# A change to a kernel

A Trainium2 kernel in raw Bass. Each change is traced through the code before it is run; then its result is given, and at the end why.

## The inputs

From the reference program:

~~~python
kernel_name = 'mk_macaron_d1_jaxref_r8_d94de5'
~~~

The reference program's inputs, by name, type and shape:

~~~text
L0_attn_x: float32 [4, 512, 128]
L0_attn_W_attn: float32 [384, 128]
L0_attn_b_attn: float32 [384]
L0_attn_W_proj: float32 [128, 128]
L0_attn_b_proj: float32 [128]
L0_ffn_wqkv: float32 [2, 128, 1536]
L0_ffn_q_scale: float32 [2, 64]
L0_ffn_k_scale: float32 [2, 64]
L0_ffn_wo: float32 [2, 512, 128]
L0_ffn_ln_g: float32 [2, 128]
L0_ffn_ln_b: float32 [2, 128]
L0_ffn_w1: float32 [2, 128, 682]
L0_ffn_b1: float32 [2, 682]
L0_ffn_w2: float32 [2, 341, 128]
L0_ffn_b2: float32 [2, 128]
~~~

## The kernel

This version passes the check below. Parts that the changes do not touch are left out, as marked.

~~~python
import math
import concourse.bass as bass
from concourse import mybir
from contextlib import ExitStack
import numpy as np
BATCH, SEQ, DIM = 4, 512, 128
HEADS, DH, WIN = 8, 64, 64
INNER = HEADS * DH
LAYERS = 2
HID = int(DIM * 4 * 2 / 3)
TILES = SEQ // 128
HB = [114, 114, HID - 228]
HO = [0, 114, 228]
# ... lines 14 to 23 left out
V_B1, V_B2, V_G, V_B, V_Q, V_V, V_P, V_O = 0, 12, 14, 16, 18, 20, 21, 22
def b1_column(l, a, m):
    return V_B1 + 4 * m + 2 * l + a
# ... lines 27 to 63 left out
def macaron(nc, x, W_attn, b_attn, W_proj, b_proj, wqkv, q_scale, k_scale, wo, ln_g, ln_b,
            w1, b1, w2, b2, cst, out):
    F, BF = mybir.dt.float32, mybir.dt.bfloat16
    FR = mybir.dt.float32r
    ALU, ACT, AX = mybir.AluOpType, mybir.ActivationFunctionType, mybir.AxisListType.X
    ctx = ExitStack()
    with ctx:
        def sb(name, shape, dt=F):
            return ctx.enter_context(nc.sbuf_tensor(name, shape, dt))
        def sem(name):
            return ctx.enter_context(nc.semaphore(name))
        PS = ctx.enter_context(nc.psum_tensor("PS", [128, 8, 512], F))
# ... lines 76 to 80 left out
        C = sb("C", [128, C_KEPT])
        ident, centre, mean = C[:, 0:128], C[:, 128:256], C[:, 256:384]
        cb = sb("cb", [128, 5, 128], BF)
        identb, mask_start, mask_inner, mask_qk, mask_kq = (cb[:, i, :] for i in range(5))
        cc = sb("cc", [128, 2])
        xT = sb("xT", [128, BATCH, SEQ])
        yT = sb("yT", [128, BATCH, SEQ + 2])
        zT = sb("zT", [128, BATCH, SEQ + 2])
# ... lines 89 to 92 left out
        w1_s = sb("w1_s", [128, LAYERS, 2 * HID])
        w2_s = sb("w2_s", [128, LAYERS, 3, DIM])
        vecs = sb("vecs", [128, 23])
# ... lines 96 to 100 left out
        hn = sb("hn", [128, SEQ])
        hc = sb("hc", [128, SEQ])
        nsq = sb("nsq", [128, BATCH, SEQ])
        rstd = sb("rstd", [128, BATCH, SEQ])
# ... lines 105 to 134 left out
        u_s = carve(3, SEQ)
# ... lines 136 to 164 left out
        otok = arena[:, beyond:beyond + BATCH * SEQ].rearrange("p (b n) -> p b n", b=BATCH)
# ... lines 166 to 195 left out
        v_ready = sem("v_ready")
# ... lines 197 to 200 left out
        qn_done = sem("qn_done")
# ... lines 202 to 213 left out
        exp_done = sem("exp_done")
# ... lines 215 to 217 left out
        pta_done = sem("pta_done")
        ptd_done = sem("ptd_done")
# ... lines 220 to 222 left out
        z_done = sem("z_done")
        vm_done = [sem(f"vm_done{i}") for i in range(2)]
        cen_done = sem("cen_done")
        hc_done = sem("hc_done")
        csq_done = sem("csq_done")
        var_done = sem("var_done")
        lnr_done = sem("lnr_done")
        rstd_done = sem("rstd_done")
        hn_done = sem("hn_done")
        g_done = sem("g_done")
        gl_done = sem("gl_done")
        a_done = sem("a_done")
        u_done = sem("u_done")
        w2_done = sem("w2_done")
        y_ready = sem("y_ready")
        x_ready = sem("x_ready")
        out_ps = sem("out_ps")
        out_sb = sem("out_sb")
        stored = sem("stored")
# ... lines 242 to 244 left out
        m_vp = sem("m_vp")
        m_f = sem("m_f")
# ... lines 247 to 273 left out
        def y_after(L, b):
            return (L + 1 + L // 2) * 4 + b + 1
        def tile(L, b, j, back):
            while j < back:
                if isinstance(b, int) and b == 0:
                    if L % 2 == 0:
                        return None
                    L, b = L - 1, BATCH
                b, back = b - 1, back - 4
            return L, b, j - back
# ... lines 284 to 289 stand in the diff
        def late(t, n):
            return not isinstance(t[1], int) or num(t) >= n
        def num(t):
            L, b, j = t
            return 16 * L + 4 * b + j
# ... lines 295 to 301 left out
        CENTRE_BANK, VARIANCE_BANK = (3, 4, 5, 6), (0, 1, 2, 7)
# ... lines 303 to 378 left out
        def _(sp):
# ... lines 380 to 385 left out
            for dst, src in load_rest:
                sp.dma_start(dst, src).then_inc(rest_loaded, 16)
            def stack_max(n):
                b, g = n // 4, n % 4
                sp.wait_ge(m_m4, n + 1)
# ... lines 391 to 393 left out
            def stack_parts(b):
                k = b % 2
                sp.wait_ge(zeroed, 2 + min(b, 1))
                if b >= 2:
                    sp.wait_ge(m_st, 24 * (b - 1))
                for i, done in enumerate((m_p1, m_p2, m_p3)):
                    sp.wait_ge(done, b + 1)
                    for j in range(3):
                        r, s = slice(3 * i + j, 72, 9), slice(3 * j + i, 72, 9)
                        sp.dma_start(kstb[k][s, :, :], partb[:, i, 1, :]).then_inc(m_stk, 16)
                        sp.dma_start(qstb[k][r, :, :], partb[:, i, 0, :]).then_inc(m_stk, 16)
            def window_values(n):
                j = n % 4
                sp.wait_ge(v_ready, n + 1)
                if n >= 2:
                    sp.wait_ge(pv_done, n - 1)
                sp.dma_start(vm[0:64, j % 2, :], v_s[0:64, j, :]).then_inc(vm_done[j % 2], 16)
                sp.dma_start(vm[64:128, j % 2, :], v_s[64:128, (j + 3) % 4, :]).then_inc(vm_done[j % 2], 16)
            sp.wait_ge(zeroed, 1)
# ... lines 413 to 419 left out
                stack_max(n)
            sp.wait_ge(m_pv, 4 * BATCH - 4)
            for l in range(LAYERS):
                sp.dma_start(wq_in[:, l, :], wqkv[l]).then_inc(w_again, 16)
# ... lines 424 to 435 stand in the diff
            def q_product(t):
                (L, b, j), n = t, num(t)
                pe.wait_ge(h_ready, n + 1)
                if isinstance(b, int) and n in (0, 16, 32):
# ... lines 440 to 442 left out
                if not (isinstance(b, int) and n == 0):
                    pe.wait_ge(qn_done, n)
                    pe.wait_ge(v_ready, n)
                split_product(qk_ps[:, 0:512], L, j, 0)
            def split_product(out, L, j, c):
                hi, lo = (h_in[:, j % 2, i, :].bitcast(FR) for i in range(2))
                w_hi, w_lo = (w[:, L % 2, 512 * c:512 * c + 512].bitcast(FR) for w in (wqkv_s, wq_low))
                mm(out, hi, w_hi, start=True, stop=False)
                mm(out, hi, w_lo, start=False, stop=False)
# ... lines 452 to 456 left out
            def qk_transposes(t):
                (L, b, j), n = t, num(t)
                pe.wait_ge(qr_done, n + 1)
                pe.wait_ge(kr_done, n + 1)
                if isinstance(b, int) and n in (0, 32):
                    pe.wait_ge(hn_done, L // 2 * SECOND_NORM + 4)
                if not (isinstance(b, int) and n < 2):
                    pe.wait_ge(pta_done, n - 1)
                    pe.wait_ge(ptd_done, n - 1)
                for i in range(8):
                    last = tr(tr_ps[:, i * 128:(i + 1) * 128], qr[:, i * 128:(i + 1) * 128], ident)
                last.then_inc(qktr_done, 1)
            def scores(t):
# ... lines 470 to 480 left out
                for c in range(2):
                    for h in range(4 * c, 4 * c + 4):
# ... lines 483 to 485 left out
                        step = (1 - 2 * k) * 512 + 64
# ... lines 487 to 491 left out
            def p_transposes(t, newer, behind):
                n = num(t)
                pe.wait_ge(pn_done, n + 1)
                if newer is not None:
                    m = num(newer)
                    pe.wait_ge(qzhi_done, m + 1)
                    pe.wait_ge(qzlo_done, m + 1)
                    pe.wait_ge(kt_done, m + 1)
                if t[2] == 1 and behind is not None:
                    pe.wait_ge(y_ready, y_after(behind[0], behind[1]))
                for h in range(HEADS):
                    last = tr(tr_ps[:, h * 128:(h + 1) * 128], p_s[:, t[2] % 2, h, :], ident)
                last.then_inc(pttr_done, 1)
            def pv(t):
                (L, b, j), n = t, num(t)
                pe.wait_ge(pta_done, n + 1)
                pe.wait_ge(ptd_done, n + 1)
                pe.wait_ge(v_ready, n + 1)
                pe.wait_ge(vm_done[j % 2], 32 * windows(t, 0))
                if not (isinstance(b, int) and n == 0):
                    pe.wait_ge(z_done, n)
                for w in range(2):
                    for h in range(HEADS):
                        r, c = 64 * (h % 2), (h // 2) * 128 + 64 * w
                        val = v_s[:, j, :] if w else vm[:, j % 2, :]
                        last = mm(o_ps[r:r + 64, c:c + 64], val[:, h * 64:(h + 1) * 64],
                                  pT[:, h, 64 * w:64 * w + 64], start=True, stop=True)
                last.then_inc(pv_done, 1)
            def project(t):
                L, n = t[0], num(t)
                pe.wait_ge(oev_done, n + 1)
                for k in range(4):
                    last = mm(o_ps[:, 0:128], wo_s[:, L % 2, k, :], oT[:, k, :], start=k == 0, stop=k == 3)
                last.then_inc(wo_done, 1)
            def mlp_centre(t):
                L, b, _ = t
# ... lines 528 to 533 left out
            def mlp(t, newest, live):
                L, b, _ = t
# ... lines 536 to 538 left out
                for m in range(3):
# ... lines 540 to 544 left out
                    mm(g_ps[m][0:HB[m]], w1_s[:, l, o:o + HB[m]], hn[:, :], start=True,
                       stop=True).then_inc(g_done, 1)
                for m in range(3):
                    if m == 0:
                        pe.wait_ge(v_ready, newest + 1)
                    if m == 1:
                        pe.wait_ge(qn_done, newest + 1)
                    mm(a_ps[m][0:HB[m]], w1_s[:, l, HO[m]:HO[m] + HB[m]], hn[:, :], start=True,
                       stop=True).then_inc(a_done, 1)
                for evicted in (qzhi_done, qzlo_done, kt_done):
                    pe.wait_ge(evicted, newest if live else newest + 1)
                for m in range(3):
                    pe.wait_ge(u_done, 3 * nq + m + 1)
                    last = mm(PS[:, 5, :], w2_s[0:HB[m], l, m, :], u_s[0:HB[m], m, :],
                              start=m == 0, stop=m == 2)
                last.then_inc(w2_done, 1)
            def step(L, b, j, live=True):
                t0, t1, t2, t3, t4 = stages(L, b, j, live)
                mlp_due = t4 is not None and j == 3
                if t2 is not None:
                    scores(t2)
                if t4 is not None:
                    project(t4)
                if t3 is not None:
                    p_transposes(t3, t2, tile(L, b, j, 5) if j == 0 else None)
                if t0 is not None:
                    q_product(t0)
                if mlp_due:
                    mlp_centre(t4)
                if t0 is not None:
                    kv_products(t0)
                if mlp_due:
                    mlp_variance(t4)
                if t1 is not None:
                    qk_transposes(t1)
                if mlp_due:
                    pe.wait_ge(lnr_done, norm_index(t4[0], t4[1]) + 1)
                if t3 is not None:
# ... lines 583 to 593 stand in the diff
                    pe.wait_ge(*freed(*USES[i - 1]))
            def slot(what, n):
                bank, b, g = bank_of(what, n), n // 4, n % 4
                if (what, n) in USES:
                    bank7(what, n)
                if what == "centre":
                    pe.wait_ge(x_ready, 5 + n)
                    mm(bank, centre, xT[:, n, :], start=True, stop=True).then_inc(cen_done, 1)
                if what == "variance":
                    pe.wait_ge(csq_done, mid_norm(n) + 1)
                    mm(bank, mean, nsq[:, 0, :], start=True, stop=True).then_inc(var_done, 1)
                if what == "q":
                    pe.wait_ge(hn_done, mid_norm(n) + 1)
                    mm(bank, wqkT[:, 0, :], hn[:, :], start=True, stop=True).then_inc(m_qk, 1)
                if what == "k":
                    mm(bank, wqkT[:, 1, :], hn[:, :], start=True, stop=True).then_inc(m_qk, 1)
# ... lines 610 to 614 left out
                if what == "max":
                    pe.wait_ge(m_max, 10 * (n + 1))
                    tr(bank[0:16, 0:128], mx[:, g, :], ident).then_inc(m_t, 1)
                if what == "pv":
                    pe.wait_ge(m_causal, 2 * (n + 1))
                    pe.wait_ge(m_vp, b + 1)
# ... lines 621 to 638 left out
                if what == "project":
                    mm(bank, wpT[:, :], yaT[:, :], start=True, stop=True).then_inc(m_pr, 1)
            def s_unit(n, i):
# ... lines 642 to 646 left out
                for col, h, qt in s_units(n)[i]:
                    w = 128 * (qt + 1)
                    mm(PS[:, 5 + u % 2, col:col + w], qstb[k][0:72, h, 128 * qt:128 * qt + 128],
                       kstb[k][0:72, h, 0:w], start=col == 0, stop=False)
                first, gap, count = ((384, 0, 1), (256, 128, 2), (384, 0, 1), (256, 128, 2), (128, 256, 2))[i]
                own = PS[:, 5 + u % 2, first:first + 128]
                own = bass.AP(own.tensor, own.offset, [list(own.ap[0]), [gap, count], [1, 128]])
                last = mm(own, identb, mask_qk.rearrange("p (o n) -> p o n", o=1).broadcast_to((128, count, 128)),
                          start=False, stop=True)
                last.then_inc(m_s, 1)
            def st_unit(n, i):
                k = (n // 8) % 2
                if i == 0 and n % 2 == 0:
                    pe.wait_ge(max_stacked[n // 2 % 4], 48 * (n // 8 + 1))
                if n:
                    pe.wait_ge(m_exp, 3 * (n - 1) + i + 1)
                for bank, col, h, kt in st_units(n)[i]:
                    w = SEQ - 128 * kt
# ... lines 665 to 685 stand in the diff
                        base = block_no * SECOND_NORM
                        if L % 2 == 0 and j == 0:
                            pe.wait_ge(lnr_done, base + 3)
                        step(L, 0, j)
                        if L == 0 and j == 0:
                            weights()
                        if L == 0 and j == 1:
                            pe.wait_ge(folded, 1)
                            pe.wait_ge(masks_done, 1)
                            pe.wait_ge(rest_loaded, 16 * len(load_rest))
                    if L == 0:
                        pe.wait_ge(scaled, 2)
# ... lines 698 to 706 stand in the diff
            def norm_mean(b, base):
                pe.wait_ge(csq_done, base + b + 1)
                mm(PS[:, VARIANCE_BANK[b], :], mean, nsq[:, b, :], start=True, stop=True).then_inc(var_done, 1)
            def small_vectors():
                pe.wait_ge(rows_loaded, 16 * len(load_rows))
                pe.wait_ge(lnr_done, 4)
                tr(PS[:, 2, 0:22], rows[:, :], ident[0:22, 0:22]).then_inc(vecs_ps, 1)
            def weights():
                pe.wait_ge(w1_loaded, 16 * len(load_w1))
                for i in range(4):
                    last = tr(PS[:, 7, i * 128:(i + 1) * 128], wa[:, i, :], ident)
                last.then_inc(w_ps, 1)
                pe.wait_ge(vecs_done, 1)
                pe.wait_ge(hn_done, 1)
# ... lines 721 to 727 left out
                mm(PS[:, 3, 12:13], wpT[:, :], vecs[:, V_V:V_V + 1], start=True, stop=True).then_inc(
# ... lines 729 to 742 left out
            pe.wait_ge(x_ready, 8)
            for r in range(ROUNDS):
                work = slots(r)
                for kind, i in ROUND:
                    if kind == "scores" and r < PAIRS:
# ... lines 748 to 750 left out
                    if kind == "slot" and work[i] is not None:
                        slot(*work[i])
            slot(*TAIL[0])
            for b in range(3):
                norm_centre(b, 9)
            slot(*TAIL[1])
            for b in range(3):
                norm_mean(b, SECOND_NORM)
            slot(*TAIL[2])
            slot(*TAIL[3])
# ... lines 761 to 767 stand in the diff
            nc.scalar.preload_act_table_set("natural_log_exp_and_others")
            for dst, src, b in load_x[1::2]:
                act.dma_start(dst, src).then_inc(x_loaded[b], 16)
            def scale_w1():
                act.wait_ge(bias_ps, 1)
                for l in range(LAYERS):
                    A(w1_s[:, l, :], w1_s[:, l, :], ACT.Copy, scale=vecs[:, V_G + l:V_G + l + 1]).then_inc(
                        scaled, 1)
            def squares(t):
                n = num(t)
# ... lines 778 to 780 left out
                A(sq, qk_ps, ACT.Square).then_inc(sq_done, 1)
            def v_evict(t):
# ... lines 783 to 787 left out
                A(v_s[:, t[2], :], v_ps, ACT.Copy).then_inc(v_ready, 1)
            def norms_of_heads(t):
                n = num(t)
                act.wait_ge(ssc_done, n + 1)
                A(nrm[:, 2, :], nrm[:, 1, :], ACT.Ln, scale=65536.0).then_inc(lnq_done, 1)
                act.wait_ge(lnq_done, n + 1)
                if not isinstance(t[1], int) or n:
                    act.wait_ge(qn_done, n)
                A(rn, nrm[:, 2, :], ACT.Exp, scale=-0.5).then_inc(r_done, 1)
            def q_upper(t):
                n = num(t)
                act.wait_ge(qktr_done, n + 1)
                if isinstance(t[1], int) and n == 0:
                    act.wait_ge(zeroed, 1)
                else:
                    act.wait_ge(sc_done, n)
                A(qz[64:128, 1::2, :], tr_ps[64:128, 0:512].rearrange("p (h n) -> p h n", h=4),
                  ACT.Copy).then_inc(qzhi_done, 1)
            def k_evict(t):
                n = num(t)
                act.wait_ge(qktr_done, n + 1)
                if late(t, 1):
                    act.wait_ge(sc_done, n)
                A(kT[:, t[2] % 2, :, :], tr_ps[:, 512:1024].rearrange("p (h n) -> p h n", h=4),
                  ACT.Copy).then_inc(kt_done, 1)
            def softmax(t, heads):
                (L, b, j), n = t, num(t)
                k = j % 2
                act.wait_ge(max_done if heads[0] else maxlo_done, n + 1)
                if heads[0] == 0 and (not isinstance(b, int) or n >= 2):
                    act.wait_ge(pttr_done, n - 1)
                    act.wait_ge(rden_done, n - 1)
                for h in heads:
                    last = A(p_s[:, k, h, :], sc_ps[:, h * 128:(h + 1) * 128], ACT.Exp,
                             bias=nmax[:, k, h:h + 1], accum_out=den[:, k, h:h + 1])
                if heads[-1] == HEADS - 1:
                    last.then_inc(exp_done, 1)
            def pt_evict(t):
                n = num(t)
                act.wait_ge(pttr_done, n + 1)
                if not isinstance(t[1], int) or n:
                    act.wait_ge(pv_done, n)
                A(pT[:, 0:4, :], tr_ps[:, 0:512].rearrange("p (h n) -> p h n", h=4),
                  ACT.Copy).then_inc(pta_done, 1)
            def o_evict(t):
                n = num(t)
                act.wait_ge(pv_done, n + 1)
                if not isinstance(t[1], int) or n:
                    act.wait_ge(wo_done, n)
                A(oT, o_ps.rearrange("p (k n) -> p k n", k=4), ACT.Copy).then_inc(oev_done, 1)
# ... lines 838 to 856 left out
            def mlp(t):
                L, b, _ = t
                nq = 4 * L + b
                for m in range(3):
# ... lines 861 to 863 left out
                    A(u_s[0:HB[m], m, :], PS[0:HB[m], (3, 4, 7)[m], :], ACT.Gelu,
                      bias=vecs[0:HB[m], b1_column(L % 2, 1, m):b1_column(L % 2, 1, m) + 1]).then_inc(gl_done, 1)
                nc.scalar.preload_act_table_set("natural_log_exp_and_others")
            def step(L, b, j, live=True):
                t0, t1, t2, t3, t4 = stages(L, b, j, live)
# ... lines 869 to 892 left out
            def slot(what, n):
                bank = bank_of(what, n)
                if what == "centre":
# ... lines 896 to 898 left out
                    A(hc[:, :], bank, ACT.Copy).then_inc(m_hc, 1)
                    act.wait_ge(m_hc, n + 1)
                    A(nsq[:, 0, :], hc[:, :], ACT.Square).then_inc(csq_done, 1)
# ... lines 902 to 904 left out
                if what == "v":
# ... lines 906 to 910 left out
                    A(v_heads(n % 2)[:, :, :, 0:HD], bank.rearrange("p (t h d) -> p t h d", t=TILES, h=NH),
                      ACT.Copy).then_inc(m_vp, 1)
                if what == "k":
                    act.wait_ge(m_f, 2 * n + 2)
                    if n:
                        act.wait_ge(m_stk, STACKED * n)
                    A(partb[:, 0, :, :], qkf, ACT.Copy).then_inc(m_p1, 1)
                if what == "pv":
                    act.wait_ge(m_pv, n + 1)
                    A(osb, bank, ACT.Copy).then_inc(m_osb, 1)
                if what == "y":
                    act.wait_ge(m_ytt, n + 1)
                    A(yaT, bank, ACT.Copy).then_inc(m_ya, 1)
            def second_part(b):
                act.wait_ge(m_r1, b + 1)
                A(partb[:, 1, :, :], qkf, ACT.Copy).then_inc(m_p2, 1)
            def exp_unit(n, i):
# ... lines 928 to 930 left out
                    act.wait_ge(m_pv, (n - 3) // 2 + 1)
                if i < 2:
                    A(pe_s[:, k + i, 0:1024], PS[:, 2 * i:2 * i + 2, :].rearrange("p a n -> p (a n)"),
                      ACT.Exp).then_inc(m_exp, 1)
# ... lines 935 to 951 stand in the diff
                        step(L, 0, j)
                        if L == 0 and j == 1:
                            scale_w1()
# ... lines 955 to 963 stand in the diff
                    norm_square(b, 0)
                if b:
                    block_deviations(0, [b - 1])
            layers(0)
            for r in range(ROUNDS):
                work = slots(r)
                for i in range(3):
                    if LAG <= r < PAIRS + LAG:
                        exp_unit(r - LAG, i)
                    if work[i] is not None:
                        slot(*work[i])
                if r in (4, 10, 18):
                    second_part(r // 8 + 1)
            slot(*TAIL[0])
            for b in range(3):
                norm_square(b, SECOND_NORM)
            slot(*TAIL[2])
            block_deviations(SECOND_NORM, range(3))
# ... lines 982 to 988 stand in the diff
            def low_part(t):
                (L, b, j), n = t, num(t)
                dve.wait_ge(hi_done, n + 1)
                V.tensor_tensor(h_in[:, j % 2, 1, :].bitcast(FR), yT[:, b, 128 * j:128 * j + 128],
                                h_in[:, j % 2, 0, :], ALU.subtract).then_inc(h_ready, 1)
            def sum_squares(t):
                n = num(t)
# ... lines 996 to 1001 left out
            def normalise(t):
                n, k = num(t), t[2] % 2
# ... lines 1004 to 1007 left out
                V.tensor_tensor(qn.rearrange("p (g d) -> p g d", d=DH),
                                qk_ps.rearrange("p (g d) -> p g d", d=DH),
                                rn.rearrange("p (g o) -> p g o", o=1).broadcast_to((128, 16, DH)),
                                ALU.mult).then_inc(qn_done, 1)
            def rotate(t):
                (L, b, j), n = t, num(t)
                k = j % 2
                dve.wait_ge(qn_done, n + 1)
                if isinstance(b, int) and n in (0, 16):
                    dve.wait_ge(tables_done, L + 1)
                if late(t, 1):
                    dve.wait_ge(qr_done, n)
                    dve.wait_ge(kr_done, n)
                V.tensor_tensor(rc.rearrange("p (c h d) -> p c h d", c=2, h=HEADS),
                                qn.rearrange("p (c h d) -> p c h d", c=2, h=HEADS),
                                cosT[:, L % 2, j, :, :].rearrange("p c (o d) -> p c o d", o=1)
                                .broadcast_to((128, 2, HEADS, DH)), ALU.mult).then_inc(rotc_done, 1)
            def rotated_rest(t):
                n, k = num(t), t[2] % 2
                dve.wait_ge(rotc_done, n + 1)
                dve.wait_ge(rots_done, n + 1)
                if late(t, 1):
                    dve.wait_ge(qktr_done, n)
                V.tensor_tensor(qr[:, 256:1024], rc[:, 256:1024], rs[:, 256:1024],
                                ALU.add).then_inc(kr_done, 1)
            def q_lower(t):
                n = num(t)
                dve.wait_ge(qktr_done, n + 1)
                if isinstance(t[1], int) and n == 0:
                    dve.wait_ge(zeroed, 1)
                else:
                    dve.wait_ge(sc_done, n)
                V.tensor_copy(qz[0:64, 0::2, :],
                              tr_ps[0:64, 0:512].rearrange("p (h n) -> p h n", h=4)).then_inc(qzlo_done, 1)
            def row_max(t, half):
                n, k, h = num(t), t[2] % 2, slice(4 * half, 4 * half + 4)
                dve.wait_ge(sc_done if half else sclo_done, n + 1)
                if not half and (not isinstance(t[1], int) or n >= 2):
                    dve.wait_ge(exp_done, n - 1)
                V.reduce_max(nmax[:, k, h], PS[:, 3 + half, :].rearrange("p (h n) -> p h n", h=4), AX,
                             negate=True).then_inc(max_done if half else maxlo_done, 1)
            def reciprocal(t):
                n, k = num(t), t[2] % 2
                dve.wait_ge(exp_done, n + 1)
                if not isinstance(t[1], int) or n >= 2:
                    dve.wait_ge(pn_done, n - 1)
                V.reciprocal(rden[:, k, :], den[:, k, :]).then_inc(rden_done, 1)
            def pt_evict(t):
                n = num(t)
                dve.wait_ge(pttr_done, n + 1)
                if not isinstance(t[1], int) or n:
                    dve.wait_ge(pv_done, n)
                V.tensor_copy(pT[:, 4:8, :],
                              tr_ps[:, 512:1024].rearrange("p (h n) -> p h n", h=4)).then_inc(ptd_done, 1)
            def residual(t):
                (L, b, j), n = t, num(t)
                dve.wait_ge(wo_done, n + 1)
                lo, up = slice(128 * j, 128 * j + 128), slice(128 * j + 1, 128 * j + 129)
                V.tensor_tensor(zT[0:64, b, lo], o_ps[0:64, 0:128], yT[0:64, b, lo], ALU.add)
                V.tensor_tensor(zT[64:128, b, up], o_ps[64:128, 0:128], yT[64:128, b, up],
                                ALU.add).then_inc(z_done, 1)
# ... lines 1069 to 1077 left out
            def mlp(t):
                L, b, _ = t
# ... lines 1080 to 1091 left out
            def block_norm(q, b):
                dve.wait_ge(rstd_done, q + 1)
                bank = CENTRE_BANK[b]
# ... lines 1095 to 1132 left out
            def step(L, b, j, live=True):
                t0, t1, t2, t3, t4 = stages(L, b, j, live)
# ... lines 1135 to 1178 left out
                if mlp_due:
                    mlp(t4)
            def add_half(b, k):
                dve.wait_ge(y_ready, y_after(2 * k + 1, b))
                V.scalar_tensor_tensor(xT[0:64, b, :], yT[0:64, b, 0:SEQ], 0.5, xT[0:64, b, :],
# ... lines 1184 to 1189 stand in the diff
                    q = mid_norm(n)
                    dve.wait_ge(rstd_done, q + 1)
                    if n:
                        dve.wait_ge(m_v, n)
                    V.tensor_tensor(hn[:, :], hc[:, :], rstd[:, 0, :], ALU.mult).then_inc(hn_done, 1)
                if what in ("q", "k"):
# ... lines 1196 to 1199 left out
                    V.scalar_tensor_tensor(qkf[:, c, :], bank, vecs[:, V_Q + c:V_Q + c + 1],
                                           C[:, C_F + c * SEQ:C_F + (c + 1) * SEQ], ALU.add,
                                           ALU.mult).then_inc(m_f, 1)
                if what == "max":
                    t = bank[0:16, 0:128]
# ... lines 1205 to 1207 left out
                    V.tensor_scalar(mpartb[0:16, 0, :], t, -1.0, None, ALU.mult).then_inc(m_m1, 1)
# ... lines 1209 to 1216 left out
                if what == "o":
# ... lines 1218 to 1222 left out
                    V.reciprocal(r4, o[:, :, :, HD:HD + 1]).then_inc(m_rec, 1)
# ... lines 1224 to 1226 left out
                    V.tensor_tensor(ytok[:, :, 32 * g:32 * g + 32].rearrange("p q (j e) -> p q j e", j=4),
                                    o[:, :, :, 0:HD], r4.broadcast_to((128, TILES, 4, HD)),
                                    ALU.mult).then_inc(m_yt, 1)
                if what == "project":
                    dve.wait_ge(m_pr, n + 1)
                    V.scalar_tensor_tensor(xT[:, n, :], bank, vecs[:, V_O:V_O + 1], xT[:, n, :],
                                           ALU.add, ALU.add).then_inc(x_ready, 1)
            def max_unit(n, i):
                u, g, c = 5 * n + i, n // 2 % 4, 8 * (n % 2)
                bank, m = PS[:, 5 + u % 2, :], mx[:, g, :]
# ... lines 1237 to 1239 left out
                if i in (0, 2):
                    o = c + 4 * (i // 2) + 3
                    last = V.reduce_max(m[:, o:o + 1], bank, AX)
                elif i in (1, 3):
                    o = c + 4 * (i // 2)
                    V.reduce_max(m[:, o + 2:o + 3], bank[:, 0:384], AX)
                    last = V.reduce_max(m[:, o:o + 1], bank[:, 384:512], AX)
# ... lines 1247 to 1257 stand in the diff
            def layers(block_no):
                for L in (2 * block_no, 2 * block_no + 1):
                    for j in range(4):
                        step(L, 0, j)
                        if L == 0 and j == 0:
                            weights()
                        if L == 0 and j == 1:
                            fold()
                    if L == 0:
                        tables(1)
                        dve.wait_ge(rest_loaded, 16 * len(load_rest))
                        split_w(1)
# ... lines 1270 to 1278 stand in the diff
                V.memset(yT[64:128, b, 0:1], 0.0)
                last = V.memset(zT[64:128, b, 0:1], 0.0)
            last.then_inc(eps_set, 1)
            for b in range(BATCH):
                dve.wait_ge(xt_ps, b + 1)
                V.tensor_copy(xT[:, b, :], PS[:, VARIANCE_BANK[b], :]).then_inc(x_ready, 1)
            block_norm(0, 0)
            dve.wait_ge(vecs_ps, 1)
            V.tensor_copy(vecs[:, 0:22], PS[:, 2, 0:22]).then_inc(vecs_done, 1)
# ... lines 1288 to 1290 left out
            add_half(3, 0)
            for r in range(ROUNDS):
                work = slots(r)
                for kind, i in ROUND:
                    if kind == "scores" and r < PAIRS:
                        max_unit(r, i)
                    if kind == "slot" and work[i] is not None:
                        slot(*work[i])
            slot(*TAIL[1])
# ... lines 1300 to 1306 stand in the diff
            def high_part(t):
                (L, b, j), n = t, num(t)
                hi, y = h_in[:, j % 2, 0, :], yT[:, b, 128 * j:128 * j + 128]
                pool.wait_ge(y_ready, y_count(L, b))
# ... lines 1311 to 1313 left out
            def sine_part(t):
                (L, b, j), n = t, num(t)
                pool.wait_ge(qn_done, n + 1)
# ... lines 1317 to 1331 left out
            def rotated_q(t):
# ... lines 1333 to 1337 left out
                P.tensor_tensor(qr[:, 0:256], rc[:, 0:256], rs[:, 0:256],
                                ALU.add).then_inc(qr_done, 1)
# ... lines 1340 to 1345 left out
            def step(L, b, j, live=True):
                t0, t1, t2, t3, t4 = stages(L, b, j, live)
                if t0 is not None and j == 0:
                    high_part(t0)
                if t1 is not None:
                    sine_part(t1)
                    rotated_q(t1)
                if t2 is not None:
                    normalise(t2)
                if t0 is not None and j < 3:
                    high_part((L, b, j + 1))
# ... lines 1357 to 1365 left out
            def drain(block_no, j):
                if block_no == 0 and j == 0:
                    pool.wait_ge(pn_done, 16 * 2 - 2)
                    pool.wait_ge(qkv_done, 16 * 2)
                    set_slot(0)
# ... lines 1371 to 1440 left out
~~~

## The check

Each version is built for the chip and then run in the instruction-level simulator with its race detector on. The run must end, and the outputs must be finite and agree with the reference within bounds. A version can fail by a data race, a semaphore race, a deadlock, NaN or inf, wrong values, a read of memory that it has not written, or a refusal by the build. The simulator fills memory that was never written with NaN and refuses most reads of bytes that still belong to an earlier tile.

## Change 1, to the kernel above

~~~diff
--- before.py
+++ after.py
@@ -284,6 +284,11 @@
         def stages(L, b, j, live):
             return [(L, b, j) if live else None] + [tile(L, b, j, k) if live or j < k else None
                                                    for k in range(1, 5)]
+        LAST = 27
+        def half_gate(h, m):
+            return PS[0:HB[m], ((3, 3, 4), (5, 5, 6))[h][m], (0, 256, 0)[m]:(256, 512, 256)[m]]
+        def half_value(h, m):
+            return PS[0:HB[m], (1, 1, 2)[m], (0, 256, 0)[m]:(256, 512, 256)[m]]
         def windows(t, ahead):
             L, b, j = t
             return 8 * L + 2 * b + (j + ahead) // 2 + 1
@@ -424,12 +429,17 @@
             sp.wait_ge(zeroed, 4)
             for n in range(8 * BATCH, 16 * BATCH):
                 window_values(n)
-            for b in range(BATCH):
+            for b in range(BATCH - 1):
                 sp.wait_ge(out_sb, b + 1)
                 sp.dma_start(out[b].rearrange("(n p) f -> p n f", p=128),
                              otok[:, b, :].rearrange("p (n f) -> p n f", f=DIM)
                              ).then_inc(stored, 16)
-            sp.wait_ge(stored, 16 * BATCH)
+            for h in range(2):
+                sp.wait_ge(out_sb, BATCH + h)
+                sp.dma_start(out[BATCH - 1, 256 * h:256 * h + 256].rearrange("(n p) f -> p n f", p=128),
+                             otok[:, BATCH - 1, 256 * h:256 * h + 256].rearrange("p (n f) -> p n f", f=DIM)
+                             ).then_inc(stored, 16)
+            sp.wait_ge(stored, 16 * (BATCH + 1))
         @block.tensor
         def _(pe):
             mm, tr = nc.tensor.matmul, nc.tensor.transpose
@@ -583,11 +593,88 @@
                     pv(t3)
                 if mlp_due:
                     mlp(t4, num(t0 if live else t4), live)
+            def half_rows(h):
+                return slice(256 * h, 256 * h + 256)
+            def last_centre(h):
+                bank = (2, 7)[h]
+                mm(PS[:, bank, 0:256], centre, zT[:, BATCH - 1, half_rows(h)], start=True,
+                   stop=True).then_inc(cen_done, 1)
+            def last_variance(h):
+                pe.wait_ge(csq_done, LAST + h + 1)
+                mm(PS[:, (2, 7)[h], 256:512], mean, nsq[:, 0, half_rows(h)], start=True,
+                   stop=True).then_inc(var_done, 1)
+            def last_gate(h):
+                pe.wait_ge(hn_done, LAST + h + 1)
+                for m in range(3):
+                    o = HID + HO[m]
+                    mm(half_gate(h, m), w1_s[:, 1, o:o + HB[m]], hn[:, half_rows(h)], start=True,
+                       stop=True).then_inc(g_done, 1)
+            def last_value(h):
+                for m in range(3):
+                    mm(half_value(h, m), w1_s[:, 1, HO[m]:HO[m] + HB[m]], hn[:, half_rows(h)], start=True,
+                       stop=True).then_inc(a_done, 1)
+            def last_down(h):
+                pe.wait_ge(gl_done, 3 * (15 + h) + 2)
+                for m in range(3):
+                    pe.wait_ge(u_done, 3 * (15 + h) + m + 1)
+                    last = mm(PS[:, (3, 5)[h], 0:256], w2_s[0:HB[m], 1, m, :], u_s[0:HB[m], m, half_rows(h)],
+                              start=m == 0, stop=m == 2)
+                last.then_inc(w2_done, 1)
             def output(b):
+                if b:
+                    pe.wait_ge(out_sb, b)
                 pe.wait_ge(x_ready, 12 + b + 1)
                 for i in range(TILES):
-                    last = tr(PS[:, b, i * 128:(i + 1) * 128], xT[:, b, i * 128:(i + 1) * 128], ident)
+                    last = tr(PS[:, 0, i * 128:(i + 1) * 128], xT[:, b, i * 128:(i + 1) * 128], ident)
                 last.then_inc(out_ps, 1)
+            def last_output(h):
+                pe.wait_ge(x_ready, 16 + h)
+                if h == 0:
+                    pe.wait_ge(out_sb, 3)
+                for i in range(2):
+                    last = tr(PS[:, (4, 0)[h], i * 128:(i + 1) * 128],
+                              xT[:, BATCH - 1, 256 * h + i * 128:256 * h + (i + 1) * 128], ident)
+                last.then_inc(out_ps, 1)
+            def last_steps():
+                _, t1, t2, t3, t4 = stages(3, BATCH, 0, False)
+                scores(t2)
+                project(t4)
+                p_transposes(t3, t2, tile(3, BATCH, 0, 5))
+                qk_transposes(t1)
+                pv(t3)
+                pe.wait_ge(qn_done, 64)
+                output(0)
+                _, t1, t2, t3, t4 = stages(3, BATCH, 1, False)
+                scores(t2)
+                project(t4)
+                p_transposes(t3, t2, None)
+                pe.wait_ge(z_done, num(t4) + 1)
+                pe.wait_ge(v_ready, 64)
+                last_centre(0)
+                pv(t3)
+                last_variance(0)
+                output(1)
+                _, t1, t2, t3, t4 = stages(3, BATCH, 2, False)
+                project(t4)
+                p_transposes(t3, t2, None)
+                pe.wait_ge(exp_done, 64)
+                last_gate(0)
+                pv(t3)
+                last_value(0)
+                t4 = stages(3, BATCH, 3, False)[4]
+                project(t4)
+                last_down(0)
+                pe.wait_ge(z_done, num(t4) + 1)
+                last_centre(1)
+                output(2)
+                last_variance(1)
+                pe.wait_ge(pta_done, 64)
+                pe.wait_ge(ptd_done, 64)
+                last_gate(1)
+                last_value(1)
+                last_output(0)
+                last_down(1)
+                last_output(1)
             def bank7(what, n):
                 i = USES.index((what, n))
                 if i:
@@ -665,21 +752,15 @@
                     last = mm(PS[:, bank, col:col + w], kstb[k][0:75, h, 128 * kt:128 * kt + 128],
                               qstb[k][0:75, h, 128 * kt:SEQ], start=True, stop=True)
                 last.then_inc(m_st, 1)
-            def drain(block_no, j):
+            def drain(j):
                 if j == 0:
-                    pe.wait_ge(qn_done, 32 * (block_no + 1))
-                    pe.wait_ge(v_ready, 32 * (block_no + 1))
-                if block_no == 0:
-                    for what in {0: ["centre"], 1: [], 2: ["variance"], 3: ["q", "k", "v"]}[j]:
-                        slot(what, 0)
-                    if j == 3:
-                        pe.wait_ge(m_f, 2)
-                        pe.wait_ge(m_vp, 1)
-                else:
-                    if j < 3:
-                        output(j)
-                    else:
-                        pe.wait_ge(out_sb, 3)
+                    pe.wait_ge(qn_done, 32)
+                    pe.wait_ge(v_ready, 32)
+                for what in {0: ["centre"], 1: [], 2: ["variance"], 3: ["q", "k", "v"]}[j]:
+                    slot(what, 0)
+                if j == 3:
+                    pe.wait_ge(m_f, 2)
+                    pe.wait_ge(m_vp, 1)
             def layers(block_no):
                 for L in (2 * block_no, 2 * block_no + 1):
                     for j in range(4):
@@ -698,9 +779,12 @@
                     with pe.Fori(1, BATCH) as b:
                         for j in range(4):
                             step(L, b, j)
-                for j in range(4):
-                    drain(block_no, j)
-                    step(L, BATCH, j, live=False)
+                if block_no == 0:
+                    for j in range(4):
+                        drain(j)
+                        step(L, BATCH, j, live=False)
+                else:
+                    last_steps()
             def norm_centre(b, wait_x):
                 pe.wait_ge(x_ready, wait_x + b)
                 mm(PS[:, CENTRE_BANK[b], :], centre, xT[:, b, :], start=True, stop=True).then_inc(cen_done, 1)
@@ -761,7 +845,6 @@
             norm_centre(3, 9)
             norm_mean(3, SECOND_NORM)
             layers(1)
-            output(3)
         @block.scalar
         def _(act):
             A = nc.scalar.activation
@@ -935,17 +1018,64 @@
                 else:
                     A(pe_s[:, k:k + 2, 1024:1280], PS[:, 4, :].rearrange("p (a n) -> p a n", a=2),
                       ACT.Exp).then_inc(m_exp, 1)
-            def drain(block_no, j):
-                if block_no == 0:
-                    for what in {0: [], 1: ["centre"], 2: [], 3: ["variance", "v", "k"]}[j]:
-                        slot(what, 0)
-                    if j == 3:
-                        second_part(0)
-                elif j:
-                    output(j - 1)
+            def drain(j):
+                for what in {0: [], 1: ["centre"], 2: [], 3: ["variance", "v", "k"]}[j]:
+                    slot(what, 0)
+                if j == 3:
+                    second_part(0)
             def output(b):
                 act.wait_ge(out_ps, b + 1)
-                A(otok[:, b, :], PS[:, b, :], ACT.Copy).then_inc(out_sb, 1)
+                A(otok[:, b, :], PS[:, 0, :], ACT.Copy).then_inc(out_sb, 1)
+            def half_rows(h):
+                return slice(256 * h, 256 * h + 256)
+            def last_output(h):
+                act.wait_ge(out_ps, 4 + h)
+                A(otok[:, BATCH - 1, half_rows(h)], PS[:, (4, 0)[h], 0:256], ACT.Copy).then_inc(out_sb, 1)
+            def last_square(h):
+                act.wait_ge(hc_done, 16 + h)
+                A(nsq[:, 0, half_rows(h)], hc[:, half_rows(h)], ACT.Square).then_inc(csq_done, 1)
+            def last_deviation(h):
+                act.wait_ge(var_done, LAST + h + 1)
+                if h == 0:
+                    act.wait_ge(hn_done, LAST)
+                A(rstd[:, 0, half_rows(h)], PS[:, (2, 7)[h], 256:512], ACT.Ln, bias=cc[:, 0:1]).then_inc(lnr_done, 1)
+                act.wait_ge(lnr_done, LAST + h + 1)
+                A(rstd[:, 0, half_rows(h)], rstd[:, 0, half_rows(h)], ACT.Exp, scale=-0.5).then_inc(rstd_done, 1)
+            def last_gelu(h):
+                for m in range(3):
+                    act.wait_ge(g_done, 3 * (15 + h) + m + 1)
+                    if h == 0:
+                        act.wait_ge(w2_done, 15)
+                    A(u_s[0:HB[m], m, half_rows(h)], half_gate(h, m), ACT.Gelu,
+                      bias=vecs[0:HB[m], b1_column(1, 1, m):b1_column(1, 1, m) + 1]).then_inc(gl_done, 1)
+            def last_steps():
+                _, t1, t2, t3, t4 = stages(3, BATCH, 0, False)
+                softmax(t2, range(0, 4))
+                softmax(t2, range(4, 8))
+                pt_evict(t3)
+                q_upper(t1)
+                k_evict(t1)
+                o_evict(t3)
+                _, t1, t2, t3, t4 = stages(3, BATCH, 1, False)
+                softmax(t2, range(0, 4))
+                output(0)
+                softmax(t2, range(4, 8))
+                pt_evict(t3)
+                last_square(0)
+                o_evict(t3)
+                last_deviation(0)
+                _, t1, t2, t3, t4 = stages(3, BATCH, 2, False)
+                pt_evict(t3)
+                output(1)
+                o_evict(t3)
+                last_gelu(0)
+                nc.scalar.preload_act_table_set("natural_log_exp_and_others")
+                last_square(1)
+                output(2)
+                last_deviation(1)
+                last_gelu(1)
+                last_output(0)
+                last_output(1)
             def layers(block_no):
                 for L in (2 * block_no, 2 * block_no + 1):
                     for j in range(4):
@@ -955,9 +1085,12 @@
                     with act.Fori(1, BATCH) as b:
                         for j in range(4):
                             step(L, b, j)
-                for j in range(4):
-                    drain(block_no, j)
-                    step(L, BATCH, j, live=False)
+                if block_no == 0:
+                    for j in range(4):
+                        drain(j)
+                        step(L, BATCH, j, live=False)
+                else:
+                    last_steps()
             act.wait_ge(eps_set, 1)
             for b in range(BATCH + 1):
                 if b < BATCH:
@@ -982,7 +1115,6 @@
             norm_square(3, SECOND_NORM)
             block_deviations(SECOND_NORM, [3])
             layers(1)
-            output(3)
         @block.vector
         def _(dve):
             V = nc.vector
@@ -1184,6 +1316,67 @@
                                        ALU.mult, ALU.add)
                 V.scalar_tensor_tensor(xT[64:128, b, :], yT[64:128, b, 1:SEQ + 1], 0.5, xT[64:128, b, :],
                                        ALU.mult, ALU.add).then_inc(x_ready, 1)
+            def half_rows(h):
+                return slice(256 * h, 256 * h + 256)
+            def last_copy(h):
+                dve.wait_ge(cen_done, LAST + h + 1)
+                V.tensor_copy(hc[:, half_rows(h)], PS[:, (2, 7)[h], 0:256]).then_inc(hc_done, 1)
+            def last_norm(h):
+                dve.wait_ge(rstd_done, LAST + h + 1)
+                V.tensor_tensor(hn[:, half_rows(h)], hc[:, half_rows(h)], rstd[:, 0, half_rows(h)],
+                                ALU.mult).then_inc(hn_done, 1)
+            def last_mlp(h):
+                b, bank, lo = BATCH - 1, (3, 5)[h], half_rows(h)
+                up = slice(256 * h + 1, 256 * h + 257)
+                for m in range(3):
+                    dve.wait_ge(a_done, 3 * (15 + h) + m + 1)
+                    dve.wait_ge(gl_done, 3 * (15 + h) + m + 1)
+                    V.scalar_tensor_tensor(u_s[0:HB[m], m, lo], half_value(h, m),
+                                           vecs[0:HB[m], b1_column(1, 0, m):b1_column(1, 0, m) + 1],
+                                           u_s[0:HB[m], m, lo], ALU.add, ALU.mult).then_inc(u_done, 1)
+                dve.wait_ge(w2_done, 16 + h)
+                V.scalar_tensor_tensor(yT[0:64, b, lo], PS[0:64, bank, 0:256], vecs[0:64, V_B2 + 1:V_B2 + 2],
+                                       zT[0:64, b, lo], ALU.add, ALU.add)
+                V.scalar_tensor_tensor(yT[64:128, b, up], PS[64:128, bank, 0:256], vecs[64:128, V_B2 + 1:V_B2 + 2],
+                                       zT[64:128, b, up], ALU.add, ALU.add).then_inc(y_ready, 1)
+            def last_half(h):
+                b, lo = BATCH - 1, half_rows(h)
+                dve.wait_ge(y_ready, y_after(3, b) + h)
+                V.scalar_tensor_tensor(xT[0:64, b, lo], yT[0:64, b, lo], 0.5, xT[0:64, b, lo],
+                                       ALU.mult, ALU.add)
+                V.scalar_tensor_tensor(xT[64:128, b, lo], yT[64:128, b, 256 * h + 1:256 * h + 257], 0.5,
+                                       xT[64:128, b, lo], ALU.mult, ALU.add).then_inc(x_ready, 1)
+            def last_steps():
+                _, t1, t2, t3, t4 = stages(3, BATCH, 0, False)
+                row_max(t2, 0)
+                row_max(t2, 1)
+                rotate(t1)
+                pt_evict(t3)
+                rotated_rest(t1)
+                residual(t4)
+                reciprocal(t2)
+                q_lower(t1)
+                add_half(0, 1)
+                _, t1, t2, t3, t4 = stages(3, BATCH, 1, False)
+                row_max(t2, 0)
+                row_max(t2, 1)
+                residual(t4)
+                last_copy(0)
+                pt_evict(t3)
+                add_half(1, 1)
+                reciprocal(t2)
+                last_norm(0)
+                _, t1, t2, t3, t4 = stages(3, BATCH, 2, False)
+                residual(t4)
+                pt_evict(t3)
+                add_half(2, 1)
+                residual(stages(3, BATCH, 3, False)[4])
+                last_mlp(0)
+                last_copy(1)
+                last_half(0)
+                last_norm(1)
+                last_mlp(1)
+                last_half(1)
             def slot(what, n):
                 bank, g = bank_of(what, n), n % 4
                 if what == "variance":
@@ -1247,11 +1440,11 @@
                 else:
                     last = V.reduce_max(m[:, c + 1:c + 6:4], bank.rearrange("p (a n) -> p a n", a=2), AX)
                 last.then_inc(m_max, 1)
-            def drain(block_no, j):
+            def drain(j):
                 if j == 0:
                     for b in range(3):
-                        add_half(b, block_no)
-                if block_no == 0 and j == 3:
+                        add_half(b, 0)
+                if j == 3:
                     for what in ("variance", "q", "k"):
                         slot(what, 0)
                     dve.wait_ge(m_v, 1)
@@ -1270,9 +1463,12 @@
                     with dve.Fori(1, BATCH) as b:
                         for j in range(4):
                             step(L, b, j)
-                for j in range(4):
-                    drain(block_no, j)
-                    step(L, BATCH, j, live=False)
+                if block_no == 0:
+                    for j in range(4):
+                        drain(j)
+                        step(L, BATCH, j, live=False)
+                else:
+                    last_steps()
             V.memset(rows[:, :], 0.0).then_inc(rows_zero, 1)
             V.memset(cc[:, 0:1], 1e-5)
             for b in range(BATCH):
@@ -1300,7 +1496,6 @@
             slot(*TAIL[3])
             block_norm(SECOND_NORM, 0)
             layers(1)
-            add_half(3, 1)
         @block.gpsimd
         def _(pool):
             P = nc.gpsimd
~~~

### Trace

1. The hunks, in order.
- Helpers: `LAST = 27`. `half_gate` uses banks 3,3,4 (h=0) and 5,5,6 (h=1). `half_value` uses banks 1,1,2. Two 256-column pieces share each first bank.
- SP: `out` for batch 3 leaves in two halves, on `out_sb` 4 and 5; `stored` reaches 80.
- PE: half-width functions, `last_steps`, and `output` always in bank 0. `drain` serves block 0 only, and the final `output(3)` is gone.
- ACT: half-width square, deviation, gelu and output, plus a new order.
- DVE: half-width copy, norm, mlp and add, plus a new order. The final `add_half(3, 1)` is gone.

2. Stages for (3, BATCH, j, False). Step 0 gives t1=63, t2=62, t3=61, t4=60. Step 1 gives t2=63, t3=62, t4=61. Step 2 gives t3=63, t4=62. Step 3 gives t4=63. Each of scores(62,63), project(60..63), p_transposes(61..63), qk_transposes(63) and pv(61..63) appears once on PE. The evictions and residuals appear once each too. Nothing is dropped.

3. Norm counts. There are 4 initial norms, 8 MLP norms, 4 middle ones, 4 initial and 8 MLP: 28 in all, so the last has index 27. `LAST + h + 1` gives 28 and 29. The MLP is the sixteenth: `hc_done` 16+h, `g_done` 46..48 then 49..51, and `w2_done` 16 and 17 all match.

4. `x_ready`: 4 + 4 + 4 = 12 before the second block, then 13, 14, 15 from `add_half`, and 16, 17 from `last_half`. PE waits 13+b and 16+h. `y_after(3, 3)` = 24, and `last_half` waits 24 and 25, which `last_mlp` raises. `out_ps` is 1..5 and `out_sb` is 1..5. The waits agree.

5. Can the new orders deadlock? In step 1, PE `last_centre(0)` needs `z_done` 62, from DVE `residual(t4)`, which needs `wo_done` 62 from the preceding `project`. ACT `last_square(0)` needs `last_copy(0)`, which follows that residual. `pv(62)` needs DVE `pt_evict`, which follows the copy. `last_variance(0)` needs the square, and ACT issues it before `o_evict(62)`. ACT `output(0)` needs `add_half(0,1)` from step 0. No cycle there.

6. Step 2 onwards. `last_gate(0)` needs `hn_done` 28; its ACT part comes after `o_evict(62)`, which needs only pv(62), already issued. `pv(63)` needs both pt evictions, and neither follows the gelus. `last_down(0)` needs u from DVE; DVE's `w2_done` 16 comes from it; `last_centre(1)` follows. ACT `output(2)` precedes `last_deviation(1)`, and PE `output(2)` precedes `last_variance(1)`, so the order agrees. `last_output(0)` needs `last_half(0)`, issued before `last_norm(1)`. It closes.

7. SBUF reuse. `rstd[:,0]` is guarded by `act.wait_ge(hn_done, LAST)`. `nsq[:,0]` follows the ACT wait on `var_done` for norm 26. `u_s` follows `w2_done` 15. The halves of `hn`, `hc` and `u_s` are disjoint. `zT[:, 3, 0:256]` on the upper partitions needs columns 0..255: column 0 is the memset and the others come from j=0 and j=1, covered by `z_done` 62.

8. PSUM bytes between phases. Bank 0 is reused under `out_sb` b. Bank 2's value piece follows the deviation through `hn_done` 28. Bank 7 follows `z_done` 64. Banks 3 and 4 follow `exp_done` 64. Banks 5 and 6 follow `pta_done` and `ptd_done` 64. Bank 1's second use follows `u_done` 48, waited for in `last_down(0)`. The bytes are ordered.

9. Are whole banks ordered too? The Trainium skill's PSUM page says that two engines on one bank and quadrant collide even at disjoint columns, a PE write against a ScalarE read included, and that guarding goes by bank × quadrant. First h=0: `last_gate(0)` writes bank 3 columns 0:256 (m=0) and 256:512 (m=1). ACT reaches `last_gelu(0)` only after `o_evict(63)`, which waits `pv_done` 64. `pv(63)` is issued after all three gates, and the skill's TensorE page says matmuls complete in program order. Gate h=0 is ordered.

10. Gate h=1. PE issues m=0 into `PS[0:114, 5, 0:256]` with `g_done` 49, then at once m=1 into `PS[0:114, 5, 256:512]`, with no wait between. ACT has finished `last_deviation(1)`, on which `hn_done` 29 depends, so it stands at `act.wait_ge(g_done, 3 * (15 + h) + m + 1)` = 49. It wakes at 49 and reads bank 5, columns 0:256, on the same quadrants while the m=1 matmul writes. No pv or eviction lies between. The two accesses are unordered and naturally overlap.

11. The value pieces have the same shape: `last_value` raises `a_done` after m=0 in bank 1 and then writes m=1 in bank 1. DVE reads m=0 after `a_done` and `gl_done` 46 or 49. Neither count includes value m=1. The gelu delay may separate them in time, but no wait does. In the removed path m=0, 1, 2 had gate banks 3, 4 and 7, so each increment released a whole bank.

12. Does another line close it? `last_down` waits `gl_done` for m=0 and m=1, which protects bank 3 or 5 against the down product only; it comes after the gate matmuls. The wait treats the bank as the unit, since the down product writes only columns 0:256. Nothing equivalent stands between gate m=1 and gelu m=0.

13. Counts, order of engines and byte reuse hold. The weak place is bank 5 in the second half, with bank 1 second: PE writes one half of the bank while ACT or DVE reads the other. By the bank rule the forecast is a PSUM bank conflict, met at `last_gate(1)` against `last_gelu(1)`. What remains uncertain is whether the detector judges by bank or by bytes; by bytes alone the version would pass.

Verdict before the run: it fails with a data race (chance of passing: 42 in 100).

### Result

The version failed with a data race.

~~~text
PsumBankConflict: PSUM bank conflict (core 0): Activation READ(PS) and the earlier PE WRITE(PS) both use PSUM bank 5, partitions 0-31, and nothing orders them: the earlier instruction is PE instruction #5334 and engine Activation is only synchronized with PE instructions through #5333.
Prior Instruction I-5232 :  PE Matmult out=[dt.float32@PS_set+2816:[[4096, 114], [1, 256]]] in=[dt.float32@hn_set+256:[[512, 128], [1, 256]], dt.float32@w1_s_set+1137:[[1364, 128], [1, 114]]] start_tensor_calc=True stop_tensor_calc=True tile_size=(128, 128) tile_position=(0, 0)  update:S[g_done]++1
Current Instruction I-7197 : ACT Activation wait:S[g_done]>=49 out=[dt.float32@arena_set+14192:[[27216, 114], [1, 256]]] in=[dt.float32@PS_set+2560:[[4096, 114], [1, 256]], dt.float32@vecs_set+3:[[23, 114], [1, 1]], 1, 0] func=ActivationFunctionType.Gelu  update:S[gl_done]++1
~~~

## Trying a fix

Step 10 found it. Offset 2816 is bank 5, column 256 (PE's m=1 gate, #5334); Activation reads offset 2560 after `g_done` 49, reaching only #5333. Gelu m=0 must count gate m=1. Step 11's bank 1 reads need the same from `a_done`.

~~~diff
--- before.py
+++ after.py
@@ -1044,5 +1044,5 @@
             def last_gelu(h):
                 for m in range(3):
-                    act.wait_ge(g_done, 3 * (15 + h) + m + 1)
+                    act.wait_ge(g_done, 3 * (15 + h) + max(m, 1) + 1)
                     if h == 0:
                         act.wait_ge(w2_done, 15)
@@ -1330,5 +1330,5 @@
                 up = slice(256 * h + 1, 256 * h + 257)
                 for m in range(3):
-                    dve.wait_ge(a_done, 3 * (15 + h) + m + 1)
+                    dve.wait_ge(a_done, 3 * (15 + h) + max(m, 1) + 1)
                     dve.wait_ge(gl_done, 3 * (15 + h) + m + 1)
                     V.scalar_tensor_tensor(u_s[0:HB[m], m, lo], half_value(h, m),
~~~

The m=0 waits become 47 and 50, so both writes to a shared bank finish before its first read. PE issues gates and values back to back without waiting on those reads, so no cycle arises and no total changes. The down product already waits for both gelus of its bank. A later bank conflict hidden by this one, or a hazard in left-out lines, remains the risk, and it looks small. Chance of passing: 86 in 100.

The patched version passed the check.

The pass confirms that the patched waits remove the conflict; the patched version was not run on a chip. This is a cure. Only the second half (counts 50) needed it: the first half's reads of banks 3 and 1 were already ordered, so the try's "need the same from `a_done`" holds for the second half alone. The `a_done` hunk was not tested alone. Not "must": separate banks in `half_gate` and `half_value` would also remove the conflict, if enough banks were free at that point. Not "back to back": `pv(t3)` stands between the first half's gates and values.

## Why change 1 failed

The deciding rule, from the Trainium skill's PSUM page, is that engines are kept apart by bank × quadrant, not by address. Before the change each full-width gate piece had a bank to itself, so its increment released all of that bank. A chip would be exposed too: the skill reports `PSUM_COLLISION` for a TensorE write against a ScalarE read at disjoint columns, mostly with wrong data read.

The trace in hindsight. The forecast was right, and step 10 decided it. Step 9 rightly cleared the first half's gates, so the patched version's larger `g_done` count there orders nothing that `pv_done` 64 had not. The doubt of step 13, banks or bytes, is settled: the detector objects to disjoint columns. Step 11's second fault was not named by a run, and it stands in the second half alone; the patched version waits for it all the same. For the first half its "no wait does" is false: before `last_mlp(0)`, DVE runs `residual` of tile 63, which waits for `wo_done` 64, and PE raises that in a `project` issued after `last_value(0)`. Step 6's "needs only pv(62)" is also inexact: `o_evict` of tile 62 waits for `wo_done` 62 as well, from a `project` issued earlier, so no cycle follows. Steps 7 and 8 rested partly on left-out lines for earlier users of the buffers and banks.

To carry over. When outputs of several matmuls are packed into one PSUM bank and each raises its own increment, check whether the first reader can start before the last write into that bank × quadrant, even at disjoint columns.
